# A change to a kernel

A Trainium2 kernel in raw Bass. Each change is traced through the code before it is run; then its result is given, and at the end why.

## The inputs

From the reference program:

~~~python
kernel_name = 'mk_conv_preact_d4_conv_nchw384_r2_eb9fee'
~~~

The reference program's inputs, by name, type and shape:

~~~text
x: float32 [2, 192, 64, 64]
L0_conv_w_qkv: float32 [576, 192]
L0_conv_w_dw3: float32 [576, 1, 3, 3]
L0_conv_w_dw5: float32 [576, 1, 5, 5]
L0_conv_w_dw7: float32 [576, 1, 7, 7]
L0_conv_w_pconv: float32 [576, 1728]
L0_conv_w_proj: float32 [192, 192]
L0_conv_temperature: float32 [8, 1, 1]
L0_conv_attn_scales: float32 [3]
L1_conv_w_qkv: float32 [576, 192]
L2_conv_W_proj: float32 [416, 192]
L2_conv_b_proj: float32 [416]
L2_conv_A_log: float32 [192, 16]
L2_conv_D: float32 [192]
L2_conv_dt_bias: float32 [192]
L2_conv_W_out: float32 [192, 192]
L2_conv_b_out: float32 [192]
L3_conv_w: float32 [192, 1, 7, 7]
L3_conv_b: float32 [192]
~~~

## The kernel

This version passes the check below. Parts that the changes do not touch are left out, as marked.

~~~python
import concourse.bass as bass
from concourse import mybir
from contextlib import ExitStack
F32 = mybir.dt.float32
BF16 = mybir.dt.bfloat16
F16 = mybir.dt.float16
ALU = mybir.AluOpType
ACT = mybir.ActivationFunctionType
AX = mybir.AxisListType.X
B, C, H, W = 2, 192, 64, 64
HW = H * W
HC = C // 2
QKV = 3 * C
HD = 24
HH = HC // HD
EPS_GN = 1e-5
BH = 2 * B
NT = 3
KS = [3, 5, 7]
PHASES = 32
BLOCKS = 128
TAPROWS = 56
YS = 3
# ... lines 24 to 32 stand in the diff
NK = 14
NBLK = B * PHASES
N_STATE = 16
CH = 1024
POOL_STATES = [2, 6, 10, 14]
VECTOR_STATES = [n for n in range(N_STATE) if n not in POOL_STATES]
class Arena:
    def __init__(self, mem, size):
        self.mem, self.size, self.at = mem, size, 0
    def take(self, *dims):
        n = 1
        for d in dims:
            n *= d
        v = self.mem[:, self.at:self.at + n]
        self.at += n
        assert self.at <= self.size, (self.at, self.size)
        if len(dims) == 2:
            v = v.rearrange("p (a b) -> p a b", a=dims[0])
        if len(dims) == 3:
            v = v.rearrange("p (a b c) -> p a b c", a=dims[0], b=dims[1])
        return v
    def take16(self, *dims, dt=BF16):
        n = 1
        for d in dims:
            n *= d
        v = self.mem[:, self.at:self.at + n // 2].bitcast(dt)
        self.at += n // 2
        assert self.at <= self.size
        if len(dims) == 2:
            v = v.rearrange("p (a b) -> p a b", a=dims[0])
        if len(dims) == 3:
            v = v.rearrange("p (a b c) -> p a b c", a=dims[0], b=dims[1])
        return v
# ... lines 66 to 69 left out
def linear(nc, out, wa, wc, o0, t, src, n0, n):
    last = None
    if t < 2:
        lo = 64 * t
        nc.tensor.matmul(out, wa[:, o0:o0 + 128], src[:, t, n0:n0 + n], start=True, stop=False)
        return nc.tensor.matmul(out, wc[lo:lo + 64, o0:o0 + 128], src[lo:lo + 64, 2, n0:n0 + n], start=False, stop=True)
    for b in range(B):
        lo = 64 * b
        nc.tensor.matmul(out[lo:lo + 64], wa[:, o0 + 128:o0 + 192], src[:, b, n0:n0 + n], start=True, stop=False)
    for b in range(B):
        lo = 64 * b
        last = nc.tensor.matmul(out[lo:lo + 64], wc[lo:lo + 64, o0 + 128:o0 + 192], src[lo:lo + 64, 2, n0:n0 + n],
                                start=False, stop=True)
    return last
def build(nc, inp, out):
    with ExitStack() as ctx:
        SIZE = 53100
        mem = ctx.enter_context(nc.sbuf_tensor("mem", [128, SIZE], F32))
        ps = ctx.enter_context(nc.psum_tensor("ps", [128, 8, 512], F32))
        n_sem = [0]
        def sem(name):
            n_sem[0] += 1
            return ctx.enter_context(nc.semaphore(f"{name}_{n_sem[0]}"))
        sem.norm_steps = [0]
        sem.product = [sem(n) for n in ("product_weights_high_part", "product_weights_low_part", "product_x_high_part",
                                        "product_x_low_part", "product_in_psum", "product_added")]
        sem.product_uses = [0, 0]
        sem.attention = [sem(n) for n in ("attn_consts", "attn_chain", "attn_square_sums", "attn_roots", "attn_k_diagonal",
                                          "attn_k_broadcast", "attn_centred", "attn_exp")]
        sem.attention_steps = [0]
        sem.norm = ([sem("norm_x_loaded") for _ in range(NT)], sem("norm_consts"), sem("norm_moments"),
                    sem("norm_vector_chain"), sem("norm_averaged"), sem("norm_rooted"), sem("norm_var_ready"),
# ... lines 102 to 108 stand in the diff
        x2 = dram("x_after_1", [B, C, HW])
        xin = inp["x"].rearrange("b c h w -> b c (h w)")
        xout = out.rearrange("b c h w -> b c (h w)")
        ar = Arena(mem, SIZE)
        ident = ar.take(128)
        gacc = ar.take(BH, 3 * HC)
        attn_w = ar.take(BH, HC)
        stats = ar.take(NT * 8, 6)
        keep = ar.at
        def fresh():
            a = Arena(mem, SIZE)
            a.at = keep
            return a
        layer0_depthwise(nc, sem, fresh(), ps, inp, xin, ident, base_d, d_dram, gacc)
        vpx = mem[:, SIZE - NT * HW:SIZE].bitcast(F16).rearrange("p (a f t c) -> p a f t c", a=2, f=PHASES, t=NT)
        early = Arena(mem, SIZE - NT * HW)
        early.at = early.size - 1400
        vt = mem[:, early.at - NT * HW:early.at].bitcast(F16).rearrange("p (a t n) -> p a t n", a=2, t=NT)
        early = (early.take(HH), early.take(2), early.take(3), early.take(HD, HD), early.take(HD), early.take(2, C),
                 early.take16(128, dt=F16))
        layer0_pointwise(nc, sem, fresh(), ps, inp, d_dram, gacc, vpx, early, ident)
        ar = fresh()
        xt = ar.take(NT, HW)
        keep = ar.at
        layer0_attention(nc, sem, fresh(), ps, inp, vpx, vt, early, ident, gacc, attn_w, xin, xt, stats)
        x2_stored = layer1(nc, sem, fresh(), ps, inp, xt, x2, ident, gacc, attn_w, stats)
        layer2(nc, sem, fresh(), ps, inp, xt, x2, x2_stored, ident, stats)
        layer3(nc, sem, fresh(), ps, inp, xt, xout, planes_d, conv_d, stats)
def group_norm(nc, sem, ar, ps, inp, layer, ident, xt, x_dram=None, dst=None, phased=None, apply=True,
               more_sp=None, more_pool=None, ready_stats=None):
    gm = ar.take(2 * 192)
    stats = ar.take(NT * 8, 6)
    mv = ar.take(NT, 2)
    sq = ar.take(NT, 1)
    gst = ar.take(NT, 2)
    var = ar.take(NT)
# ... lines 145 to 150 left out
    before = sem.norm_steps[0]
    steps = (NT * 8 if ready_stats is None else 0) + NT + 1 + 4 + 7
    sem.norm_steps[0] = before + steps
    stats = stats if ready_stats is None else ready_stats
    dst = xt if dst is None else dst
# ... lines 156 to 159 left out
    with nc.Block() as block:
        @block.sync
        def _(sp):
            if x_dram is not None:
                for t in range(NT):
                    for p0, b, c0, n in pieces(t):
                        sp.dma_start(xt[p0:p0 + n, t, :], x_dram[b, c0:c0 + n, :]).then_inc(loaded[t], 16)
            if L == 0:
                sp.dma_start(ident, inp["ident"]).then_inc(consts, 16)
# ... lines 169 to 176 left out
        def _(dve):
# ... lines 178 to 182 left out
            for t in range(NT):
                if x_dram is not None:
                    dve.wait_ge(loaded[t], 16 * len(pieces(t)))
                for k in range(8 if ready_stats is None else 0):
                    last = nc.vector.bn_stats(stats[:, t * 8 + k, :], xt[:, t, 512 * k:512 * k + 512])
                    last.then_inc(chain, 1)
# ... lines 189 to 217 left out
            elif apply:
                nc.vector.tensor_scalar(dst[:, 0], xt[:, 0], rs[:, 0:1], nb[:, 0:1], ALU.mult, ALU.add).then_inc(normed[0], 1)
                nc.vector.tensor_scalar(dst[:, 1], xt[:, 1], rs[:, 1:2], nb[:, 1:2], ALU.mult, ALU.add).then_inc(normed[1], 1)
        @block.tensor
        def _(pe):
            pe.wait_ge(consts, 16 * (L + 2))
            pe.wait_ge(stat_done, L + 1)
            for t in range(NT):
                last = linear(nc, ps[:, t, 0:2], gm[:, 0:192], gm[:, 192:384], 0, t, mv, 0, 2)
            last.then_inc(averaged, 1)
        @block.scalar
        def _(act):
            act.wait_ge(ready, L + 1)
            nc.scalar.activation(sd, var, ACT.Sqrt).then_inc(rooted, 1)
            act.wait_ge(chain, before + steps)
            if phased is not None:
                for r in range(4):
                    o, x = by_phase(2, r)
                    nc.scalar.activation(o, x, ACT.Identity, bias=nb[:, 2:3], scale=rs[:, 2:3]).then_inc(normed[2], 1)
            elif apply:
                nc.scalar.activation(dst[:, 2], xt[:, 2], ACT.Identity, bias=nb[:, 2:3],
                                     scale=rs[:, 2:3]).then_inc(normed[2], 1)
    return rs, nb
def layer0_depthwise(nc, sem, ar, ps, inp, xin, ident, base_d, d_dram, spare):
    xn = ar.take(NT, HW)
    at = ar.at
    raw = ar.take(NT, HW)
    group_norm(nc, sem, ar, ps, inp, 0, ident, raw, x_dram=xin, phased=xn)
    ar.at = at
# ... lines 247 to 253 stand in the diff
    wh = [ar.take16(2 * WB + MD, dt=F16) for _ in range(2)]
    stg = [ar.take16(2 * BP, 4 * BLOCKS, dt=F16) for _ in range(NSTG)]
    pw = xn.rearrange("p t n -> p (t n)")[:, 0:NK * QKV].bitcast(F16).rearrange("p (a k n) -> p a k n", a=2, k=NK)
    pw32 = xn.rearrange("p t n -> p (t n)")[:, NK * QKV:NK * QKV + NK // 2 * QKV].rearrange("p (k n) -> p k n", n=QKV)
    PW_AT = 28
    base_loaded = sem("l0_base_weights")
    pw_in = sem("l0_pconv_weights_loaded")
# ... lines 261 to 269 stand in the diff
    base_stored = [sem("l0_base_stored") for _ in range(NSTB)]
    w_loaded = [sem("l0_taps_loaded") for _ in range(NTB)]
    w_hi = sem("l0_taps_high_part")
    w_lo = sem("l0_taps_low_part")
    win_loaded = [sem("l0_window_loaded") for _ in range(NWIN)]
    dw_sum = sem("l0_depthwise_in_psum")
    dw_hi = sem("l0_depthwise_high_part")
    dw_lo = sem("l0_depthwise_low_part")
    d_stored = [sem("l0_depthwise_stored") for _ in range(NSTG)]
    def width(m):
        return 64 if m == 4 else 128
    def base_steps(n):
        m, k = n // BP, n % BP
        if m + 1 < NM and k < 4:
            return [(m + 1, 2 * k), (m + 1, 2 * k + 1)]
        return []
    def base_before(n, k):
# ... lines 287 to 297 stand in the diff
        return (w32[n % NTB].rearrange("p (c s) -> p c s", s=TAPS0)[0:64 + TAPROWS, :, 0:MD],
                [wh[n % 2][0:64 + TAPROWS, a * WB:a * WB + WB].rearrange("p (c s) -> p c s", s=YS * MD)[:, :, 2 * MD:3 * MD] for a in range(2)])
    def edge_taps(n, q):
        size, pitch = 8 * (q + 1), MD + PHASES - 8 * (q + 1)
        at = MD + 16 * (0, 1, 3)[q]
        src = w32[n % NTB].rearrange("p (c s) -> p c s", s=TAPS0)[0:64 + TAPROWS, :, at:at + 2 * size]
        dst = [wh[n % 2][0:64 + TAPROWS, a * WB + PHASES * q:a * WB + PHASES * q + WB].rearrange("p (c s) -> p c s", s=YS * MD)
               [:, :, 0:2 * pitch].rearrange("p c (o s) -> p c o s", o=2)[:, :, :, 0:size] for a in range(2)]
        return src.rearrange("p c (o s) -> p c o s", o=2), dst
    NTAP = 4
    def dw_banks(u):
        return 2 + 2 * (u % 3)
    def stg_part(n, k, a):
        return stg[n % NSTG][0:MD, :, 256 * a:256 * a + 256].rearrange("p (t q) n -> p t q n", t=2)[:, :, 2 * k:2 * k + 2]
    def dw_psum(u):
        return ps[0:MD, dw_banks(u):dw_banks(u) + 2, :].rearrange("p t (q n) -> p t q n", q=2)
    with nc.Block() as block:
        @block.sync
        def _(sp):
            def load_taps(n):
                for t in range(2):
                    sp.dma_start(w32[n % NTB][64 * t:64 * t + TAPROWS], inp["wd"][TAPROWS * t:TAPROWS * (t + 1), n * BP * TAPS0:(n + 1) * BP * TAPS0]
                                 ).then_inc(w_loaded[n % NTB], 16)
            def store_base(m, g):
                j = 8 * m + g
# ... lines 323 to 343 stand in the diff
                    sp.dma_start(d_dram[:, QKV * k + 2 * BP * n:QKV * k + 2 * BP * (n + 1)], stg[n % NSTG][PHASES * k:PHASES * (k + 1)]
                                 ).then_inc(d_stored[n % NSTG], 16)
            sp.dma_start(w, inp["wbase"]).then_inc(base_loaded, 16)
            sp.wait_ge(taps_cleared, NTB)
            for n in range(NTB):
# ... lines 349 to 358 stand in the diff
                if n >= 1:
                    store_out(n - 1)
                if n + 2 < NBATCH:
                    if n >= 1:
                        sp.wait_ge(dw_sum, UPB * n)
                    if (n + 2) % BP == 0:
                        wait_stored((n + 2) // BP)
                    load_windows(n + 2)
                if n + NTB < NBATCH:
                    sp.wait_ge(w_lo, NTAP * (n + 1))
                    sp.wait_ge(w_hi, NTAP * (n + 1))
# ... lines 370 to 376 stand in the diff
                        if h:
                            sp.wait_ge(pw_lo, 1)
                        sp.dma_start(pw32, inp["pw"][:, NK // 2 * h:NK // 2 * (h + 1)]).then_inc(pw_in, 16)
            store_out(NBATCH - 1)
            for k in range(NSTG):
                sp.wait_ge(d_stored[k], 48 * (NBATCH // NSTG))
        @block.tensor
        def _(pe):
            def base(m, g):
                if m:
                    pe.wait_ge(base_lo, 2 * (8 * m + g))
                elif g >= 3:
                    pe.wait_ge(base_lo, 2 * (g - 2))
                c0, x = 128 * m, slice(512 * g, 512 * g + 512)
                for b in range(B):
                    nc.tensor.matmul(base_psum(m, g, b), w[:, 0, c0:c0 + width(m)], xn[:, b, x], start=True, stop=False)
                for b in range(B):
                    p = slice(64 * b, 64 * b + 64)
                    nc.tensor.matmul(base_psum(m, g, b), w[p, 1, c0:c0 + width(m)], xn[p, 2, x], start=False, stop=True).then_inc(base_sum, 1)
            def unit(n, k):
                u = UPB * n + k
                if u >= 3:
                    pe.wait_ge(dw_lo, u - 2)
                for pair in (2 * k, 2 * k + 1):
                    for o in (1, 0, 2):
                        lo, hi = 8 * (o == 0), BLOCKS - 8 * (o == 2)
# ... lines 403 to 413 stand in the diff
            for g in range(8):
                base(0, g)
            for n in range(NBATCH):
                for k in range(UPB):
# ... lines 418 to 424 stand in the diff
        @block.scalar
# ... lines 426 to 437 stand in the diff
                    act.wait_ge(dw_sum, UPB * (n - 1))
                else:
                    act.wait_ge(taps_cleared, NTB + 2 * (n + 1))
                src, dst = dense_taps(n)
                nc.scalar.copy(dst[0], src).then_inc(w_hi, 1)
                for q in range(3):
                    src, dst = edge_taps(n, q)
                    nc.scalar.copy(dst[0], src).then_inc(w_hi, 1)
            def unit(n, k):
                u = UPB * n + k
                act.wait_ge(dw_sum, u + 1)
                if k == 0 and n >= NSTG:
                    act.wait_ge(d_stored[n % NSTG], 48 * (n // NSTG))
                nc.scalar.copy(stg_part(n, k, 0), dw_psum(u)).then_inc(dw_hi, 1)
            taps(0)
            for g in range(8):
                base(0, g)
            for n in range(NBATCH):
                for k in range(UPB):
                    for m, g in base_before(n, k):
                        base(m, g)
                    unit(n, k)
                    if k == 1 and n + 1 < NBATCH:
                        taps(n + 1)
                if n in (PW_AT + 1, PW_AT + 4):
                    h = (n - PW_AT) // 3
                    act.wait_ge(pw_in, 16 * (h + 1))
# ... lines 465 to 481 stand in the diff
                nc.gpsimd.tensor_tensor(dst[1], src, dst[0], ALU.subtract).then_inc(w_lo, 1)
# ... lines 483 to 504 stand in the diff
                dve.wait_ge(dw_hi, u + 1)
                nc.vector.tensor_tensor(stg_part(n, k, 1), dw_psum(u), stg_part(n, k, 0), ALU.subtract).then_inc(dw_lo, 1)
            for k in range(NTB):
                nc.vector.memset(w32[k][32:64], 0.0).then_inc(taps_cleared, 1)
            for k in range(2):
                for a in range(2):
                    nc.vector.memset(wh[k][:, a * WB:a * WB + WB + MD * a].bitcast(F32), 0.0).then_inc(taps_cleared, 1)
            for g in range(8):
                base(0, g)
            for n in range(NBATCH):
                for k in range(UPB):
                    for m, g in base_before(n, k):
                        base(m, g)
                    unit(n, k)
                if n in (PW_AT + 2, PW_AT + 5):
                    h = (n - PW_AT) // 3
                    dve.wait_ge(pw_hi, h + 1)
                    half = slice(NK // 2 * h, NK // 2 * (h + 1))
                    nc.vector.tensor_tensor(pw[:, 1, half], pw32, pw[:, 0, half], ALU.subtract).then_inc(pw_lo, 1)
def layer0_pointwise(nc, sem, ar, ps, inp, d_dram, gacc, vpx, early, ident):
    NSLOT = 3
    pw = ar.take16(2, NK, QKV, dt=F16)
    dbuf = ar.take16(NSLOT, NK * 1024, dt=F16)
# ... lines 528 to 534 left out
    NJ = PHASES // 2
    HALF = QKV // 2
# ... lines 537 to 540 left out
    sem.loads = [(d_loaded[k % NSLOT][k // NSLOT], 48 * ((NJ - 1 - k % NSLOT) // NSLOT + 1)) for k in range(2 * NSLOT)]
# ... lines 542 to 547 left out
    sem.wproj = sem("l0_wproj_loaded")
# ... lines 549 to 551 left out
    with nc.Block() as block:
        @block.sync
        def _(sp):
            for j in range(NJ):
                if j >= NSLOT:
                    sp.wait_ge(acc_done, 4 * (j - NSLOT + 1))
                for f in range(2):
                    src, dst = d_dram[2 * j + f], dbuf[:, j % NSLOT, :, 512 * f:512 * f + 512]
                    sp.dma_start(dst[:, 0:NK - 1], src[0:128 * (NK - 1)].rearrange("(k p) n -> p k n", p=128)).then_inc(d_loaded[j % NSLOT][f], 16)
                    for h in range(2):
                        sp.dma_start(dst[64 * h:64 * h + 64, NK - 1], src[128 * (NK - 1):3 * QKV]).then_inc(d_loaded[j % NSLOT][f], 16)
# ... lines 563 to 570 left out
        def _(pe):
# ... lines 572 to 584 left out
            def gram(i):
# ... lines 586 to 588 left out
                for h in range(2):
                    ins = nc.tensor.matmul(ps[0:HC, 4 + b, HC * h:HC * h + HC], x[:, h * HC:(h + 1) * HC], x[:, C + h * HC:C + (h + 1) * HC],
                                           start=(f == 0 and h == 0), stop=(f == PHASES - 1), skip_group_check=True)
# ... lines 592 to 601 left out
            for b in range(B):
                for x in range(2):
                    for h in range(2):
                        c0 = C * x + HC * h
                        ins = nc.tensor.matmul(ps[0:HC, 6, 4 * x + 2 * b + h:4 * x + 2 * b + h + 1], sqsum[:, b, c0:c0 + HC], ones,
# ... lines 607 to 625 left out
        def _(act):
            nc.scalar.copy(ident16, ident)
            for i in range(NBLK):
# ... lines 629 to 633 left out
                nc.scalar.copy(qkv[:, i % 2, 0:HALF], ps[:, bank, 0:HALF])
                nc.scalar.copy(qkv[:, i % 2, HALF:2 * C], ps[:, bank + 1, 0:2 * C - HALF])
                main, rest = v_parts(i)
                nc.scalar.copy(main[:, 0], ps[:, bank + 1, 2 * C - HALF:2 * C - HALF + 128])
                nc.scalar.copy(rest[:, 0], ps[:, bank + 1, 2 * C - HALF + 128:HALF]).then_inc(qkv_out, 1)
            act.wait_ge(gram_sum, NBLK)
            nc.scalar.copy(gacc[0:HC, :, HC:2 * HC].rearrange("p (b h) c -> p b h c", b=B),
                           ps[0:HC, 4:6, 0:2 * HC].rearrange("p b (h c) -> p b h c", h=2))
            act.wait_ge(norm_sum, 1)
            nc.scalar.copy(gacc[0:HC, 0, 0:2 * BH], ps[0:HC, 6, 0:2 * BH])
def layer0_attention(nc, sem, ar, ps, inp, vpx, vt, early, ident, gacc, attn_w, xin, xt, stats):
    x_loaded = sem("l0_x_loaded")
    bm, temp, scl, tri, order, wp, ident16 = early
    attention(nc, sem, ar, ps, inp, ident, gacc, attn_w, 0, (bm, temp, scl, tri, order), (xt, xin, x_loaded), (vpx, vt, ident16))
    mm = ar.take(3 * C)
    m_sum = sem("l0_m_in_psum")
    with nc.Block() as block:
# ... lines 651 to 660 left out
        def _(act):
            act.wait_ge(m_sum, 1)
            nc.scalar.copy(mm.rearrange("p (b c) -> p b c", b=3), ps[:, 0:3, 0:C])
# ... lines 664 to 668 left out
def attention(nc, sem, ar, ps, inp, ident, gacc, attn_w, layer, constants, load=None, turn=None):
# ... lines 670 to 692 left out
    ar.at = at
# ... lines 694 to 697 left out
    with nc.Block() as block:
        @block.sync
        def _(sp):
            if load is not None:
                for t in range(NT):
                    for p0, b, c0, n in pieces(t):
                        sp.dma_start(load[0][p0:p0 + n, t, :], load[1][b, c0:c0 + n, :]).then_inc(load[2], 16)
        @block.tensor
        def _(pe):
            def turned(i):
                f0, t = 4 * (i // NT), i % NT
                if i >= NT:
                    pe.wait_ge(v_out, i - NT + 1)
                for a in range(2):
                    for q in range(4):
                        ins = nc.tensor.matmul(ps[:, 2 + 2 * t + a, 128 * q:128 * q + 128], vpx[:, a, f0 + q, t], ident16,
# ... lines 714 to 720 left out
            for i in range(NT, NT * PHASES // 4 if layer == 0 else NT):
                turned(i)
        @block.scalar
        def _(act):
            def out_of_psum(i):
                act.wait_ge(v_sum, i + 1)
                g, t = i // NT, i % NT
                nc.scalar.copy(vt[:, :, t, 512 * g:512 * g + 512], ps[:, 2 + 2 * t:4 + 2 * t, :]).then_inc(v_out, 1)
# ... lines 729 to 734 left out
            for i in range(3 * NT, NT * PHASES // 4 if layer == 0 else 3 * NT):
                out_of_psum(i)
        @block.vector
        def _(dve):
# ... lines 739 to 746 left out
            idb = bc(ident[P_, 0:HC].unsqueeze(1), [HC, BH, HC])
            if layer == 0:
                step(V.tensor_copy(ssq[P_].rearrange("p x b -> p (x b)"), gacc[P_, 0, 0:2 * BH]))
            for x, lo in ((0, 0), (1, 2 * HC)) if layer else ():
                step(V.tensor_tensor(tmp[P_], gacc[P_, :, lo:lo + HC], idb, ALU.mult))
# ... lines 752 to 758 left out
            step(V.tensor_tensor(sc[P_], gacc[P_, :, HC:2 * HC], ps[P_, 0, 0:BH * HC].rearrange("p (a c) -> p a c", a=BH), ALU.mult))
# ... lines 760 to 779 left out
            for k, top in enumerate(parts):
# ... lines 781 to 789 left out
                dst = wsum if k == 0 else em
                step(V.tensor_tensor(dst[P_], em[P_], bc(se[P_].unsqueeze(2), [HC, BH, HD]), ALU.mult))
# ... lines 792 to 797 left out
def product_block(nc, sem, ar, ps, tag, src, w, ia, ic, xt, stats, x_from=None, x_to=None, x_wait=None, bias=None,
# ... lines 799 to 801 left out
    w16 = [ar.take16(w.free_size(), dt=F16) for _ in range(2)]
    if parts is None:
        x16 = [ar.take16(2 * NT, 512, dt=F16).rearrange("p (s t) n -> p s t n", s=2) for _ in range(2)]
# ... lines 805 to 809 left out
    sem.product_uses[0] = use + 1
    sem.product_uses[1] = splits + (parts is None)
# ... lines 812 to 817 left out
    def operand(xa, t, k):
        return x16[k % 2][:, xa, t] if parts is None else parts[xa][:, t, 512 * k:512 * k + 512]
# ... lines 820 to 822 left out
    with nc.Block() as program:
        @program.sync
        def _(sp):
            if x_from is not None:
                sp.wait_ge(x_wait[0], x_wait[1])
            for h in range(4):
                s = slice(1024 * h, 1024 * h + 1024)
                if x_from is not None:
                    if h >= 2:
                        sp.wait_ge(added, q0 + 2 * NT * (h - 1))
                    for t in range(NT):
                        for p0, b, c0, n in pieces(t):
                            sp.dma_start(xr[p0:p0 + n, h % 2, t], x_from[b, c0:c0 + n, s]).then_inc(loaded[h % 2], 16)
                elif x_to is not None:
                    sp.wait_ge(added, q0 + 2 * NT * (h + 1))
                    for t in range(NT):
                        for p0, b, c0, n in pieces(t):
                            sp.dma_start(x_to[b, c0:c0 + n, s], xt[p0:p0 + n, t, s]).then_inc(stored, 16)
        @program.tensor
        def _(pe):
# ... lines 843 to 845 left out
            for k in range(NK):
# ... lines 847 to 855 left out
                for t in range(2):
                    for n, (a, xa) in enumerate(PASSES):
                        nc.tensor.matmul(out[t], w16[a][:, ia[t]:ia[t] + 128], operand(xa, t, k), start=(n == 0), stop=False)
                for n, (a, xa) in enumerate(PASSES):
                    for t in range(2):
                        p = slice(64 * t, 64 * t + 64)
                        ins = nc.tensor.matmul(out[t], w16[a][p, ic:ic + 128], operand(xa, 2, k)[p], start=False, stop=(n == 2))
# ... lines 863 to 865 left out
                for n, (a, xa) in enumerate(PASSES):
                    for b in range(B):
                        nc.tensor.matmul(out[64 * b:64 * b + 64], w16[a][:, ia[b] + 128:ia[b] + C], operand(xa, b, k), start=(n == 0), stop=False)
                for n, (a, xa) in enumerate(PASSES):
                    for b in range(B):
                        p = slice(64 * b, 64 * b + 64)
                        ins = nc.tensor.matmul(out[p], w16[a][p, ic + 128:ic + C], operand(xa, 2, k)[p], start=False, stop=(n == 2))
                ins.then_inc(summed, 1)
        @program.scalar
        def _(act):
            def high(k):
                if k >= 2:
                    act.wait_ge(summed, q0 + NT * (k - 1))
                nc.scalar.copy(x16[k % 2][:, 0], src[:, :, 512 * k:512 * k + 512]).then_inc(x_hi, 1)
# ... lines 880 to 895 left out
        def _(pool):
            for k in range(NK if parts is None else 0):
                pool.wait_ge(x_hi, k0 + k + 1)
                nc.gpsimd.tensor_tensor(x16[k % 2][:, 1], src[:, :, 512 * k:512 * k + 512], x16[k % 2][:, 0], ALU.subtract).then_inc(x_lo, 1)
# ... lines 900 to 925 left out
def layer1(nc, sem, ar, ps, inp, xt_, x2, ident, gacc, attn_w, stats):
    xn = ar.take(NT, HW)
    at = ar.at
    group_norm(nc, sem, ar, ps, inp, 1, ident, xt_, dst=xn, ready_stats=stats)
    ar.at = at
# ... lines 931 to 950 left out
    with nc.Block() as block:
# ... lines 952 to 958 left out
        def _(pe):
            for k in range(NB + 1):
                if k < NB:
                    if k >= 2:
                        pe.wait_ge(tout, k - 1)
                    for m, t in enumerate(SRC):
                        ins = nc.tensor.transpose(ps[:, k % 2, 128 * m:128 * m + 128], xn[:, t, 128 * k:128 * k + 128], ident)
# ... lines 966 to 978 left out
            for b in range(B):
                for rb, _, c0, n in parts(b):
                    for kb in range(2):
                        kn = 64 if kb else 128
                        ins = nc.tensor.matmul(ps[0:n, 4 + 2 * b + rb, 0:2 * C], xx[0:kn, 2 * b + kb, c0:c0 + n],
# ... lines 984 to 1002 left out
        def _(act):
            for k in range(NB):
                act.wait_ge(tsum, k + 1)
                nc.scalar.copy(xt[:, k % 2, :], ps[:, k % 2, 0:2 * C]).then_inc(tout, 1)
            act.wait_ge(xxsum, 1)
            nc.scalar.copy(xx.rearrange("p (b r) c -> p b r c", b=B)[:, :, 0, :],
                           ps[:, 2, 0:2 * C].rearrange("p (b c) -> p b c", b=B)).then_inc(xxout, 1)
            nc.scalar.copy(xx.rearrange("p (b r) c -> p b r c", b=B)[0:64, :, 1, :],
                           ps[0:64, 3, 0:2 * C].rearrange("p (b c) -> p b c", b=B)).then_inc(xxout, 1)
            act.wait_ge(tts, 1)
            nc.scalar.copy(tt.rearrange("p (b r) c -> p b r c", b=B)[:, :, 0, :],
                           ps[:, 4:8, 0:2 * C].rearrange("p (b r) c -> p b r c", b=B)[:, :, 0, :])
            nc.scalar.copy(tt.rearrange("p (b r) c -> p b r c", b=B)[0:64, :, 1, :],
                           ps[0:64, 4:8, 0:2 * C].rearrange("p (b r) c -> p b r c", b=B)[:, :, 1, :]).then_inc(tto, 1)
            act.wait_ge(gsum, 1)
            nc.scalar.copy(gacc[0:HC, :, 0:2 * HC], ps[0:HC, 0:4, 0:2 * HC])
            nc.scalar.copy(gacc[0:HC, :, 2 * HC:3 * HC], ps[0:HC, 4:8, 0:HC])
    ar.at = at + 2 * 2 * C + B * 2 * C + 2 * 2 * C + B * 2 * 2 * C + 2 * C + HH
    attention(nc, sem, ar, ps, inp, ident, gacc, attn_w, 1, (bm1,))
# ... lines 1022 to 1029 left out
    with nc.Block() as block:
        @block.tensor
        def _(pe):
            for bh in range(BH):
                ins = nc.tensor.transpose(ps[0:HC, 0, bh * HC:(bh + 1) * HC], attn_w[0:HC, bh, :], ident[0:HC, 0:HC])
# ... lines 1035 to 1044 left out
        def _(act):
            act.wait_ge(a_sum, 1)
            nc.scalar.copy(awt[0:HC], ps[0:HC, 0, 0:BH * HC].rearrange("p (a c) -> p a c", a=BH)).then_inc(a_out, 1)
            act.wait_ge(m_sum, 1)
            nc.scalar.copy(ma, ps[:, 1:3, 0:C])
            for b in range(B):
                nc.scalar.copy(mc[64 * b:64 * b + 64], ps[64 * b:64 * b + 64, 3 + b, 0:C]).then_inc(m_out, 1)
    return product_block(nc, sem, ar, ps, "l1", xn, mm, (0, C), 2 * C, xt_, stats, x_to=x2)
def layer2(nc, sem, ar, ps, inp, xt, x2, x2_stored, ident, stats):
# ... lines 1054 to 1062 left out
    b3 = ar.take16(HW)
    hs = ar.take(N_STATE)
    bc_d = nc.dram_tensor("l2_bc", [B, 2 * N_STATE, HW], F32).ap()
# ... lines 1066 to 1070 left out
    ar.at = at
    w16 = [ar.take16(2, NPR, dt=F16) for _ in range(2)]
    x16 = [ar.take16(2 * NT, 512, dt=F16).rearrange("p (s t) n -> p s t n", s=2) for _ in range(2)]
    assert ar.at <= ring_at
    ar.at = ring_at
# ... lines 1076 to 1082 left out
    ar.at = at
# ... lines 1084 to 1086 left out
    def load_weights(sp):
        sp.dma_start(stage[0:96], inp["sel2"]).then_inc(sel_loaded, 16)
        for dst, src in ((wst[:, 0], inp["w2a"]), (wst[:, 1], inp["w2c"]), (woa, inp["wo2a"]), (woc, inp["wo2c"]),
                          (cols[:, 0:15], inp["cols2"]), (na, inp["alog2"]), (bias_s, inp["bcbias2"])):
            sp.dma_start(dst, src).then_inc(loaded, 16)
# ... lines 1092 to 1096 left out
    group_norm(nc, sem, norm_at, ps, inp, 2, ident, xt, more_sp=load_weights, more_pool=convert_selector, ready_stats=stats)
# ... lines 1098 to 1129 left out
    with nc.Block() as block:
# ... lines 1131 to 1147 left out
        def _(pe):
# ... lines 1149 to 1159 left out
            for k in range(NK2):
# ... lines 1161 to 1163 left out
                def by_image(i, c0):
                    out = bank(i)
                    for n, (a, xa) in enumerate(PASSES):
                        for b in range(B):
                            nc.tensor.matmul(out[64 * b:64 * b + 64], w16[a][:, 0, c0:c0 + 64], x[:, xa, b], start=(n == 0), stop=False)
                    for n, (a, xa) in enumerate(PASSES):
                        for b in range(B):
                            p = slice(64 * b, 64 * b + 64)
                            ins = nc.tensor.matmul(out[p], w16[a][p, 1, c0:c0 + 64], x[p, xa, 2], start=False, stop=(n == 2))
                    ins.then_inc(summed, 1)
                def two_tiles(i, c0):
                    for t in range(2):
                        for n, (a, xa) in enumerate(PASSES):
                            nc.tensor.matmul(bank(i + t), w16[a][:, 0, c0:c0 + 128], x[:, xa, t], start=(n == 0), stop=False)
                    for n, (a, xa) in enumerate(PASSES):
                        for t in range(2):
                            p = slice(64 * t, 64 * t + 64)
                            ins = nc.tensor.matmul(bank(i + t), w16[a][p, 1, c0:c0 + 128], x[p, xa, 2], start=False, stop=(n == 2))
# ... lines 1182 to 1198 left out
        def _(act):
            def high(k):
                if k >= 2:
                    act.wait_ge(summed, NOUT * (k - 1))
                nc.scalar.copy(x16[k % 2][:, 0], xn[:, :, 512 * k:512 * k + 512]).then_inc(x_hi, 1)
            def out(k, i, dst, bias):
                act.wait_ge(summed, NOUT * k + i + 1)
                nc.scalar.activation(dst[:, 512 * k:512 * k + 512], ps[:, (NOUT * k + i) % 8, :], ACT.Identity, bias=bias, scale=1.0 / WSCALE
# ... lines 1207 to 1266 left out
    ar.at = ring_at
# ... lines 1268 to 1287 left out
    py = ps[:, 6:8, :]
# ... lines 1289 to 1292 left out
    def vector_count(t, j, n):
        return len(VECTOR_STATES) * (j + NCH * t) + VECTOR_STATES.index(n) + 1
    def pool_count(t, j, n):
        return len(POOL_STATES) * (j + NCH * t) + POOL_STATES.index(n) + 1
# ... lines 1297 to 1300 left out
    def pool_slot(n):
        return POOL_STATES.index(n) % 2
    with nc.Block() as block:
        @block.sync
        def _(sp):
            def spread(dst, row, t, j, done):
                for h in range(2):
                    b = t if t < 2 else h
                    sp.dma_start(dst[64 * h:64 * h + 64], bc_d[b, row, j * CH:j * CH + CH].partition_broadcast(64)).then_inc(done, 16)
# ... lines 1310 to 1323 left out
        def _(pe):
# ... lines 1325 to 1330 left out
            def accumulate(t, j, n):
# ... lines 1332 to 1334 left out
                for a in range(2):
                    ins = nc.tensor.matmul(py[:, a, :], ident, hh[:, n % 4, 512 * a:512 * a + 512],
# ... lines 1337 to 1353 left out
        def _(act):
            def keep_state(t, j, n):
                act.wait_ge(scan_done, count(t, j, n) + 3)
                nc.scalar.copy(hs[:, n:n + 1], hh[:, n % 4, CH - 1:CH]).then_inc(carried, 1)
# ... lines 1358 to 1362 left out
            def chunk(t, j, first=False, last=False):
                for n in range(N):
# ... lines 1365 to 1385 left out
                    if last and t + 1 < NT:
# ... lines 1387 to 1394 left out
            for t in range(NT):
# ... lines 1396 to 1402 left out
                chunk(t, NCH - 1, last=True)
# ... lines 1404 to 1419 left out
        def _(dve):
# ... lines 1421 to 1446 left out
            def chunk(t, j, first=False, last=False):
                for n in range(N):
# ... lines 1449 to 1453 left out
                    if n == 1 and not first:
                        add_y(t, j, halves(y[:, t, bass.ds((j - 1) * CH, CH)]), 2 * t + 1 + last)
# ... lines 1456 to 1460 left out
                    if last and t + 1 < NT:
# ... lines 1462 to 1466 left out
            for t in range(NT):
# ... lines 1468 to 1472 left out
                chunk(t, NCH - 1, last=True)
            add_y(NT - 1, NCH, halves(y[:, NT - 1, HW - CH:HW]), 2 * NT)
    ar.at = at
    bo = cols[:, 0:15].rearrange("p (t k) -> p t k", t=NT)[:, :, 4]
    product_block(nc, sem, ar, ps, "l2", y, wo, (0, 0), C, xt, stats, x_from=x2, x_wait=x2_stored, bias=bo)
def layer3(nc, sem, ar, ps, inp, xt, xout, planes_d, conv_d, stats):
# ... lines 1479 to 1482 left out
    M3 = PHASES
    WC = BP * YS * M3
    pl = ar.take16(2, TAPROWS * 2 * PLANE, dt=F16)
    cv = pl.rearrange("p a n -> p (a n)").bitcast(F32)[:, 0:NT * HW].rearrange("p (t n) -> p t n", t=NT)
    pl = pl.rearrange("p a (c r h n) -> p a c r h n", r=4, h=2, n=PLANE)
    wh = ar.take16(2, NB3 * WC, dt=F16)
    at = ar.at
    win = ar.take16(NW, BP, PITCH, dt=F16)
    end = ar.at
    ar.at = at
    w32 = [ar.take(3 * WC) for _ in range(2)]
    ar.at = max(ar.at, end)
# ... lines 1495 to 1526 left out
    def grid(v):
        return v.rearrange("p c r h (y x) -> p (c r h) y x", x=8)[:, :, 1:17]
    def flat(v):
        return v.rearrange("p f (y x) -> p f y x", x=8)
    def taps_of(n, q, o, t, a):
        c0 = (n * BP + q) * YS * M3 + o * M3
        return wh[64 * t:64 * t + TAPROWS, a, c0:c0 + M3]
    def bank(n):
        return 2 * (n % 4)
    def load_taps(sp, i):
        sp.dma_start(w32[i % 2][0:64 + TAPROWS], inp["wd3"][:, 3 * WC * i:3 * WC * (i + 1)]).then_inc(tap_in[i % 2], 16)
# ... lines 1538 to 1541 left out
    with nc.Block() as block:
        @block.sync
        def _(sp):
            sp.dma_start(bias, inp["b3"]).then_inc(bias_in, 16)
            for t in range(NT):
# ... lines 1547 to 1551 left out
                for p0, b, c0, n in pieces(t):
                    sp.dma_start(planes_d[b, c0:c0 + n].rearrange("c f n -> c (f n)"),
# ... lines 1554 to 1558 left out
            for n in range(NB3):
# ... lines 1560 to 1563 left out
                for t in range(2):
                    for b in range(B):
                        c0 = CB * n + BP * t
                        sp.dma_start(win[64 * t:64 * t + TAPROWS, n % NW, :, 2 * PLANE * b:2 * PLANE * b + 2 * PLANE],
                                     planes_d[b, c0:c0 + BP].rearrange("c f n -> f c n")).then_inc(win_in[n % NW], 16)
# ... lines 1569 to 1571 left out
            for t in range(NT):
# ... lines 1573 to 1575 left out
                for p0, b, c0, n in pieces(t):
                    sp.dma_start(cv[p0:p0 + n, t], conv_d[b, c0:c0 + n]).then_inc(conv_in[t], 16)
            for t in range(NT):
                for h in range(2):
                    s = slice(HW // 2 * h, HW // 2 * (h + 1))
                    sp.wait_ge(added, 8 * t + 4 * h + 4)
                    for p0, b, c0, n in pieces(t):
                        sp.dma_start(xout[b, c0:c0 + n, s], xt[p0:p0 + n, t, s]).then_inc(out_stored, 16)
            sp.wait_ge(out_stored, 128)
        @block.tensor
        def _(pe):
            for n in range(NB3):
# ... lines 1588 to 1593 left out
                for h in range(2):
                    for o in range(YS):
                        for i, (a, xa) in enumerate(((0, 0), (1, 0), (0, 1))):
                            for j in range(4):
                                for t in range(2):
                                    x = win[64 * t:64 * t + TAPROWS, n % NW, 4 * h + j].rearrange("p (b h n) -> p b h n", b=B, h=2)
                                    out = ps[M3 * j:M3 * j + M3, bank(n) + t, 256 * h:256 * h + 256].rearrange("p (b n) -> p b n", b=B)
                                    ins = nc.tensor.matmul(out, taps_of(n, 4 * h + j, o, t, a), x[:, :, xa, 8 * o:8 * o + 128],
# ... lines 1602 to 1605 left out
        def _(act):
# ... lines 1607 to 1612 left out
            def taps(i):
                act.wait_ge(tap_in[i % 2], 16 * (i // 2 + 1))
                nc.scalar.copy(wh[0:64 + TAPROWS, 0, 3 * WC * i:3 * WC * (i + 1)], w32[i % 2][0:64 + TAPROWS]).then_inc(tap_hi, 1)
            def shift_right(t):
                k = t % 2
                act.wait_ge(x_lo, 4 * (t + 1))
                nc.scalar.copy(grid(pl[:, k, 8:11])[:, :, :, 1:8], grid(pl[:, k, 5:8])[:, :, :, 0:7]).then_inc(shifted, 1)
# ... lines 1620 to 1626 left out
            for n in range(NB3):
# ... lines 1628 to 1630 left out
                nc.scalar.copy(stg[:, n % NSTG, :].rearrange("p (t n) -> p t n", t=2), ps[:, bank(n):bank(n) + 2, :]).then_inc(conv_out, 1)
                act.wait_ge(conv_out, n + 1)
                for b in range(B):
                    dst = conv_d[b, CB * n:CB * n + CB].rearrange("(g j) (f n) -> (j f) g n", j=4, f=M3)
                    act.dma_start(dst, stg[:, n % NSTG, :].rearrange("p (g b n) -> p g b n", g=4, b=B)[:, :, b]).then_inc(conv_stored[n % NSTG], 16)
        @block.gpsimd
        def _(pool):
            def taps(i):
                pool.wait_ge(tap_hi, i + 1)
                s = slice(3 * WC * i, 3 * WC * (i + 1))
                q = slice(0, 64 + TAPROWS)
                nc.gpsimd.tensor_tensor(wh[q, 1, s], w32[i % 2][q], wh[q, 0, s], ALU.subtract).then_inc(tap_lo, 1)
# ... lines 1643 to 1645 left out
        def _(dve):
# ... lines 1647 to 1661 left out
            for t in range(NT):
# ... lines 1663 to 1671 left out
                V.tensor_copy(grid(pl[:, k, 11:14])[:, :, :, 0:7], grid(pl[:, k, 0:3])[:, :, :, 1:8]).then_inc(shifted, 1)
# ... lines 1673 to 1687 left out
def layouts(v):
    import numpy as np
    f = np.float32
    o = {"x": v["x"], "ident": np.eye(128, dtype=f)}
# ... lines 1692 to 1700 left out
    wd = np.zeros((2, TAPROWS, QKV // 2, TAPS0), f)
    place = {(1, q, ro): 32 * q + 8 * ro for q in range(3) for ro in range(4)}
    for q in range(3):
        for m in range(q + 1):
            place[0, q, m] = MD + 16 * (0, 1, 3)[q] + 8 * m
            place[2, q, 3 - q + m] = MD + 16 * (0, 1, 3)[q] + 8 * (q + 1) + 8 * m
    rows = [(0, p, r) for p in range(8) for r in range(4)]
    rows += [(-1, p, r) for p in (5, 6, 7) for r in range(4)] + [(1, p, r) for p in (0, 1, 2) for r in range(4)]
    for n, (s, p, r) in enumerate(rows):
        for o_, q, po, ro in np.ndindex(YS, 3, 8, 4):
            dy, dx, k = 4 * (o_ - 1) + r - ro, 8 * s + p - po, KS[q] // 2
            if max(abs(dy), abs(dx)) <= k:
                for t in range(2):
                    wd[t, n, :, place[o_, q, ro] + po] = dws[q].reshape(-1, 2, BP, *dws[q].shape[1:])[:, t, :, dy + k, dx + k].reshape(-1)
    o["wd"] = wd.reshape(2 * TAPROWS, QKV // 2 * TAPS0)
    pT = v["L0_conv_w_pconv"].T
    pT = np.concatenate([pT, pT[-64:]], 0)
    o["pw"] = pT.reshape(NK, 128, QKV).transpose(1, 0, 2)
# ... lines 1719 to 1743 left out
    w3 = v["L3_conv_w"][:, 0].reshape(C // (2 * BP), 2, BP, 7, 7)
    wd3 = np.zeros((64 + TAPROWS, C // (2 * BP), BP, YS, PHASES), f)
# ... lines 1746 to 1751 left out
    o["wd3"] = wd3.reshape(64 + TAPROWS, C // 2 * YS * PHASES)
    o["b3"] = packed_vec(v["L3_conv_b"])
    return o
def kernel(**inputs):
# ... lines 1756 to 1760 left out
    for name, a in layouts({k: np.asarray(a) for k, a in inputs.items()}).items():
        a = np.ascontiguousarray(a)
        arrays[f"in_{name}"] = a
        aps[name] = nc.dram_tensor(f"in_{name}", a.shape, mybir.dt.from_np(a.dtype), kind="ExternalInput").ap()
    res = nc.dram_tensor("out_0", (B, C, H, W), F32, kind="ExternalOutput").ap()
# ... lines 1766 to 1768 left out
~~~

## The check

Each version is built for the chip and then run in the instruction-level simulator with its race detector on. The run must end, and the outputs must be finite and agree with the reference within bounds. A version can fail by a data race, a semaphore race, a deadlock, NaN or inf, wrong values, a read of memory that it has not written, or a refusal by the build. The simulator fills memory that was never written with NaN and refuses most reads of bytes that still belong to an earlier tile. The race detector takes semaphore waits and drains, with what follows from them, as order. Queue order serves between TensorE's matmuls and transposes, except in the row-tile case below; on another engine it does not order a compute instruction's write after an earlier compute instruction's read, whatever the distance. It also counts as data races, when nothing orders them, two engines on one PSUM bank and 32-partition quadrant, reads included; two matmuls from different row tiles of one tiling mode into one bank and quadrant; and two Pool instructions in which different Q7 cores both read or both write the same 16 partitions, the cores being counted from each operand's start partition. A wait on an engine's compute instruction covers its earlier compute instructions. Most reads of SBUF or PSUM bytes last written under another tensor's name are refused, padding included.

## Change 1, to the kernel above

~~~diff
--- before.py
+++ after.py
@@ -24,9 +24,9 @@
 MD = 3 * PHASES
 PLANE = 18 * 8
 PITCH = 4 * PLANE
-PITCH0 = 4 * BLOCKS
+PLANE0 = 16 * 9
+PITCH0 = 4 * PLANE0
 TAPS0 = 2 * MD
-SHIFTED = [0, 1, 2, 5, 6, 7]
 BP = 8
 UPB = BP // 2
 NBATCH = QKV // (2 * BP)
@@ -102,7 +102,7 @@
                     [sem("norm_tile_done") for _ in range(NT)])
         def dram(name, shape):
             return nc.dram_tensor(name, shape, F32).ap()
-        base_d = nc.dram_tensor("base_phases", [TAPROWS, QKV, PITCH0], F16).ap()
+        base_d = nc.dram_tensor("base_phases", [PHASES, QKV, PITCH0], F16).ap()
         d_dram = nc.dram_tensor("depthwise_out", [PHASES, 3 * QKV, 4 * BLOCKS], F16).ap()
         planes_d = nc.dram_tensor("l3_planes", [B, C, TAPROWS, 2 * PLANE], F16).ap()
         conv_d = dram("l3_conv", [B, C, HW])
@@ -247,7 +247,6 @@
     NM, NSTB, NWIN, NSTG, NTB = 5, 4, 3, 3, 3
     w = spare.rearrange("p a c -> p (a c)").rearrange("p (a c) -> p a c", a=2)
     stb = ar.take16(NSTB, 4, PITCH0, dt=F16)
-    ext = ar.take16(len(SHIFTED), 4, PITCH0, dt=F16)
     win = ar.take16(NWIN, BP, PITCH0, dt=F16)
     WB = BP * YS * MD
     w32 = [ar.take(BP * TAPS0) for _ in range(NTB)]
@@ -261,9 +260,8 @@
     pw_hi = sem("l0_pconv_weights_high")
     pw_lo = sem("l0_pconv_weights_low")
     taps_cleared = sem("l0_taps_cleared")
-    ext_cleared = sem("l0_shifted_cleared")
-    ext_done = sem("l0_base_shifted")
-    ext_stored = [sem("l0_shifted_stored") for _ in SHIFTED]
+    pads_cleared = sem("l0_base_pads_cleared")
+    win_cleared = sem("l0_windows_cleared")
     base_sum = sem("l0_base_in_psum")
     base_hi = sem("l0_base_high_part")
     base_lo = sem("l0_base_low_part")
@@ -287,11 +285,8 @@
         steps = base_steps(n)
         return steps[k // 2:k // 2 + 1] if k % 2 == 0 else []
     def stb_part(m, g, a, b):
-        return stb[0:width(m), (8 * m + g) % NSTB, :, BLOCKS * (2 * a + b):BLOCKS * (2 * a + b) + BLOCKS]
-    def shifts_to(m, g):
-        return len(SHIFTED) * m + sum(q <= g for q in SHIFTED)
-    def grid(v):
-        return v.rearrange("p r (h y x) -> p (r h) y x", h=4, x=8)
+        plane = stb[0:width(m), (8 * m + g) % NSTB, :, PLANE0 * (2 * a + b):PLANE0 * (2 * a + b) + PLANE0]
+        return plane.rearrange("p r (y x) -> p r y x", x=9)[:, :, :, 1:9]
     def base_psum(m, g, b):
         return ps[0:width(m), (2 * (g % 3) if m == 0 else 0) + b, :]
     def dense_taps(n):
@@ -323,21 +318,18 @@
                 sp.wait_ge(base_lo, 2 * j + 2)
                 sp.dma_start(base_d[4 * g:4 * g + 4, 128 * m:128 * m + width(m)].rearrange("r c n -> c r n"),
                              stb[0:width(m), j % NSTB]).then_inc(base_stored[j % NSTB], 16)
-            def store_shifted(m, g):
-                if g in SHIFTED:
-                    row = 32 + 4 * (g - 5) if g >= 5 else 44 + 4 * g
-                    sp.wait_ge(ext_done, shifts_to(m, g))
-                    sp.dma_start(base_d[row:row + 4, 128 * m:128 * m + width(m)].rearrange("r c n -> c r n"),
-                                 ext[0:width(m), SHIFTED.index(g)]).then_inc(ext_stored[SHIFTED.index(g)], 16)
             def wait_stored(m):
                 for slot in range(NSTB):
                     sp.wait_ge(base_stored[slot], 32 * (m + 1))
-                for slot in range(len(SHIFTED)):
-                    sp.wait_ge(ext_stored[slot], 16 * (m + 1))
             def load_windows(n):
                 slot, c0 = n % NWIN, 2 * BP * n
                 for t in range(2):
-                    sp.dma_start(win[64 * t:64 * t + TAPROWS, slot], base_d[:, c0 + BP * t:c0 + BP * t + BP]).then_inc(win_loaded[slot], 16)
+                    src = base_d[:, c0 + BP * t:c0 + BP * t + BP].rearrange("f c n -> f (c n)")
+                    dst = win[64 * t:64 * t + TAPROWS, slot].rearrange("f c n -> f (c n)")
+                    last = BP * PITCH0
+                    sp.dma_start(dst[0:32], src).then_inc(win_loaded[slot], 16)
+                    sp.dma_start(dst[32:44, 1:last], src[20:32, 0:last - 1]).then_inc(win_loaded[slot], 16)
+                    sp.dma_start(dst[44:56, 0:last - 1], src[0:12, 1:last]).then_inc(win_loaded[slot], 16)
             def store_out(n):
                 sp.wait_ge(dw_lo, UPB * (n + 1))
                 for k in range(3):
@@ -349,10 +341,8 @@
                 load_taps(n)
             for g in range(8):
                 store_base(0, g)
-                if g:
-                    store_shifted(0, g - 1)
-            store_shifted(0, 7)
             wait_stored(0)
+            sp.wait_ge(win_cleared, 1)
             for n in range(2):
                 load_windows(n)
             for n in range(NBATCH):
@@ -370,7 +360,6 @@
                     load_taps(n + NTB)
                 for m, g in base_steps(n):
                     store_base(m, g)
-                    store_shifted(m, g)
                 for h in range(2):
                     if n == PW_AT + 3 * h:
                         sp.wait_ge(base_sum, 2 * 8 * NM)
@@ -403,11 +392,11 @@
                         for i, (a, xa) in enumerate(((0, 0), (1, 0), (0, 1))):
                             for t in range(2):
                                 p = slice(64 * t, 64 * t + TAPROWS)
-                                x = win[p, n % NWIN, pair, 2 * BLOCKS * xa:2 * BLOCKS * xa + 2 * BLOCKS]
-                                x = x.rearrange("p (b n) -> p b n", b=B)[:, :, lo + 8 * (o - 1):hi + 8 * (o - 1)]
+                                x = win[p, n % NWIN, pair, 2 * PLANE0 * xa:2 * PLANE0 * xa + 2 * PLANE0]
+                                x = x.rearrange("p (b y x) -> p b y x", b=B, x=9)[:, :, lo // 8 + o - 1:hi // 8 + o - 1, 1:9]
                                 out = ps[0:MD, dw_banks(u) + t, 256 * (pair % 2):256 * (pair % 2) + 256]
                                 c0 = a * WB + YS * MD * pair + MD * (0, 2, 1)[o]
-                                ins = nc.tensor.matmul(out.rearrange("p (b n) -> p b n", b=B)[:, :, lo:hi], wh[n % 2][p, c0:c0 + MD], x,
+                                ins = nc.tensor.matmul(out.rearrange("p (b y x) -> p b y x", b=B, x=8)[:, :, lo // 8:hi // 8], wh[n % 2][p, c0:c0 + MD], x,
                                                        start=(o == 1 and i == 0), stop=(o == 2 and i == 2), skip_group_check=True)
                 ins.then_inc(dw_sum, 1)
             pe.wait_ge(base_loaded, 16)
@@ -418,7 +407,7 @@
                     for m, g in base_before(n, k):
                         base(m, g)
                     if k == 0:
-                        pe.wait_ge(win_loaded[n % NWIN], 32 * (n // NWIN + 1))
+                        pe.wait_ge(win_loaded[n % NWIN], 96 * (n // NWIN + 1))
                         pe.wait_ge(w_hi, NTAP * (n + 1))
                         pe.wait_ge(w_lo, NTAP * (n + 1))
                     unit(n, k)
@@ -426,12 +415,13 @@
         def _(act):
             def base(m, g):
                 j = 8 * m + g
+                if j == 0:
+                    act.wait_ge(pads_cleared, 1)
                 for b in range(B):
                     act.wait_ge(base_sum, 2 * j + b + 1)
                     if b == 0 and j >= NSTB:
                         act.wait_ge(base_stored[j % NSTB], 16 * (j // NSTB))
-                        act.wait_ge(ext_done, shifts_to((j - NSTB) // 8, (j - NSTB) % 8))
-                    nc.scalar.copy(stb_part(m, g, 0, b), base_psum(m, g, b).rearrange("p (r n) -> p r n", r=4)).then_inc(base_hi, 1)
+                    nc.scalar.copy(stb_part(m, g, 0, b), base_psum(m, g, b).rearrange("p (r y x) -> p r y x", r=4, x=8)).then_inc(base_hi, 1)
             def taps(n):
                 act.wait_ge(w_loaded[n % NTB], 32 * (n // NTB + 1))
                 if n >= 2:
@@ -465,17 +455,6 @@
                     nc.scalar.copy(pw[:, 0, NK // 2 * h:NK // 2 * (h + 1)], pw32).then_inc(pw_hi, 1)
         @block.gpsimd
         def _(pool):
-            def shift(m, g):
-                if g in SHIFTED:
-                    pool.wait_ge(base_lo, 2 * (8 * m + g) + 2)
-                    if m:
-                        pool.wait_ge(ext_stored[SHIFTED.index(g)], 16 * m)
-                    src, dst = grid(stb[0:width(m), (8 * m + g) % NSTB]), grid(ext[0:width(m), SHIFTED.index(g)])
-                    if g >= 5:
-                        src, dst = src[:, :, :, 0:7], dst[:, :, :, 1:8]
-                    else:
-                        src, dst = src[:, :, :, 1:8], dst[:, :, :, 0:7]
-                    nc.gpsimd.tensor_copy(dst, src).then_inc(ext_done, 1)
             def split_taps(n):
                 pool.wait_ge(w_hi, NTAP * (n + 1))
                 src, dst = dense_taps(n)
@@ -483,22 +462,18 @@
                 for q in range(3):
                     src, dst = edge_taps(n, q)
                     nc.gpsimd.tensor_tensor(dst[1], src, dst[0], ALU.subtract).then_inc(w_lo, 1)
-            nc.gpsimd.memset(ext.rearrange("p s r n -> p (s r n)").bitcast(F32), 0.0).then_inc(ext_cleared, 1)
+            nc.gpsimd.memset(stb.rearrange("p s r n -> p (s r n)").bitcast(F32), 0.0).then_inc(pads_cleared, 1)
+            nc.gpsimd.memset(win.rearrange("p s c n -> p (s c n)").bitcast(F32), 0.0).then_inc(win_cleared, 1)
             split_taps(0)
-            pool.wait_ge(ext_cleared, 1)
-            for g in range(8):
-                shift(0, g)
             for n in range(NBATCH):
                 if n + 1 < NBATCH:
                     split_taps(n + 1)
-                for m, g in base_steps(n):
-                    shift(m, g)
         @block.vector
         def _(dve):
             def base(m, g):
                 for b in range(B):
                     dve.wait_ge(base_hi, 2 * (8 * m + g) + b + 1)
-                    nc.vector.tensor_tensor(stb_part(m, g, 1, b), base_psum(m, g, b).rearrange("p (r n) -> p r n", r=4),
+                    nc.vector.tensor_tensor(stb_part(m, g, 1, b), base_psum(m, g, b).rearrange("p (r y x) -> p r y x", r=4, x=8),
                                             stb_part(m, g, 0, b), ALU.subtract).then_inc(base_lo, 1)
             def unit(n, k):
                 u = UPB * n + k
~~~

### Trace

1. The diff in order.
   - Constants: PLANE0 = 144, PITCH0 rises from 512 to 576, SHIFTED goes.
   - `base_d` shrinks from 56 to 32 rows.
   - `ext` is removed from the arena.
   - Semaphores `ext_*` go; `pads_cleared` and `win_cleared` come.
   - `stb_part` becomes a 9-wide grid view at columns 1:9; `shifts_to` and `grid` go.
   - SP: `store_shifted` and its waits go; `load_windows` issues three DMAs per t instead of one; a wait on `win_cleared` is added.
   - PE: moving and output patterns become b, y, x; the `win_loaded` wait becomes 96 per round.
   - ACT: waits on `pads_cleared` at j = 0; the `ext_done` wait goes.
   - Pool: `shift` goes; memsets of `stb` and `win` replace that of `ext`.
   - DVE: the base subtraction uses the new view.

2. Space. `stb` grows from 4096 to 4608 words and `win` from 6144 to 6912, while `ext` gave back 6·4·512/2 = 6144 words. The net is a fall of 4864 words, so the arena has more room than before.

3. View shapes. `stb` is [128, 4, 4, 576]. For a = 1, b = 1 the plane is 432:576, giving y = 16, x = 9, and 1:9 keeps 8 columns. `base_psum` has 512 columns, read as r = 4, y = 16, x = 8. The shapes agree at [w, 4, 16, 8]. The strides are 576, 9, 1, which is three free dims. `stg_part` already gives ScalarE and VectorE three free dims that do not merge (t, q, n with a 256-of-512 row). The start is an odd fp16 element, and the Trainium skill's SBUF page asks only for a multiple of the element size. The VectorE instruction has one PSUM input and one SBUF input. Legal.

4. Who writes the pads of `stb` before the store reads them? `nc.gpsimd.memset(stb...)` fills all 128 partitions and all four slots, 9216 fp16 = 4608 fp32 words, then increments `pads_cleared`. ACT waits for it at j = 0 before its first copy. DVE waits `base_hi`, and SP waits `base_lo` before `store_base`, so both follow from that wait. Later copies touch only 1:9 of each row, so the pads stay zero for j = 4 up to 39. The memset waits on nothing, and ACT's preceding `taps(0)` needs only loads and the DVE clearing, so no cycle forms.

5. Reuse of an `stb` slot without the `ext_done` wait. That wait protected the Pool's reads of `stb`, which are gone. The last reader is the store DMA. At j = 4 ACT waits `base_stored[0]` ≥ 16, at j = 39 `base_stored[3]` ≥ 144; one store per slot is in flight. DVE's low part comes after ACT's `base_hi`. Closed.

6. Is all of `base_d` written? Group g writes rows 4g:4g+4, g = 0..7, hence 32 rows; m = 0..4 covers 4·128 + 64 = 576 channels; all 576 columns of each come from `stb`. `wait_stored(m)` needs 32·(m+1) per slot, and each m stores 8 groups over 4 slots, two of 16 each. Batches 8m to 8m+7 use channels of m, and the wait stands at (n+2) % 8 == 0. Every row read has landed.

7. Are the shifted rows the right pixels? In `layouts`, rows 32 to 43 are (s = -1, p = 5, 6, 7), rows 44 to 55 are (s = 1, p = 0, 1, 2). Base row index is 4p + r, so p = 5..7 is 20:32 and p = 0..2 is 0:12, as in the DMAs. With s = -1 the value at x must come from x-1: `dst[32:44, 1:last]` takes `src[20:32, 0:last - 1]`, a shift by one flat element. Grid column 1 takes source column 0, a zero pad. With s = 1, column 8 takes the next row's column 0, again a pad; at y = 15 it takes position 0 of the next plane or channel, also a pad.

8. What remains at the ends? `last` = 4608. Element 0 of rows 32 to 43 is not loaded; it lies in column 0, which no matmul reads. Element 4607 of rows 44 to 55 is not loaded but is read: last pair, a = 1, b = 1, y = 15, x = 8. Is it initialised? The Pool memset covers all three slots (13824 fp16 = 6912 words), and no load writes that element afterwards, so it is zero for each of the 36 batches.

9. Order of memset and loads. SP executes `sp.wait_ge(win_cleared, 1)` before `load_windows(0)`. All later loads are issued by SP behind this wait. The three destinations 0:32, 32:44, 44:56 of each t are disjoint partitions, stepped through dim 0 alone. Each row is at most 9216 contiguous bytes, far from the descriptor limit the DMA page names.

10. Semaphore count. Each load makes 2·3 = 6 DMAs of 16, so 96. Batch 0 waits 96, batch 3 on slot 0 waits 192, batch 35 on slot 2 waits 96·12 = 1152. Can a later load fill an earlier count? Load 3 is issued in trip n = 1 after `dw_sum` ≥ 4, by which time PE has passed batch 0's wait. Load 37 does not exist, since n + 2 < 36. In general load n+2 uses the slot of batch n-1, and `dw_sum` ≥ 4n means all its matmuls are finished. Both the write-after-read and the semaphore order hold.

11. Matmul patterns. o = 1: lo = 0, hi = 128, y 0:16 into 0:16. o = 0: lo = 8, input y 0:15 into output 1:16. o = 2: hi = 120, input 1:16 into 0:15. Free sizes are 2·16·8 = 256 or 2·15·8 = 240 on both sides. The moving strides 144, 9, 1 are three free dims, within the 4-D operand layout the SBUF page describes. The output remains inside 256 columns of one bank, two t in two banks as before. `start` still falls on o = 1, covering every column.

12. Pool neighbours. The two memsets write separate bytes, and all operands of `split_taps` and the memsets start at partition 0, so the Q7 core mapping is equal. With `shift` gone, does `split_taps(n+1)` run too early? It waits `w_hi` ≥ 4(n+2), and ACT gives that only after `taps_cleared` or `dw_sum` for the `wh` slot. `taps_cleared` covers `wh` for the first two. Nothing relied on the removed waits.

13. Leftovers. No printed line still names `ext`, `SHIFTED` or `shifts_to`; `layer3` defines its own `grid`. The `stb` and `win` memsets reuse the norm's `raw` region after its block, whose closing order the kernel already relies on.

14. Weighing. No fault was met. The riskiest new access is the matmul's read of element 4607 in rows 44 to 55, closed by the Pool memset of `win` with SP's `sp.wait_ge(win_cleared, 1)`. A small doubt remains over the builder's handling of the three-dim moving pattern. The version is expected to pass.

Verdict before the run: it passes the check (chance of passing: 88 in 100).

### Result

The version passed the check. It also gave the right result on a Trainium2 chip.

## Why change 1 passed

A near version produced NaN or inf:

~~~text
NonfiniteError: base_phases has 12 nan elements, 0.021701388888888888%
~~~

From that version to this one (the hunks that bear on the fault; 3 others are left out):

~~~diff
--- before.py
+++ after.py
@@ -103,6 +103,5 @@
         def dram(name, shape):
             return nc.dram_tensor(name, shape, F32).ap()
-        base_flat = nc.dram_tensor("base_phases", [PHASES * QKV * PITCH0], F16).ap()
-        base_d = base_flat.rearrange("(f c n) -> f c n", f=PHASES, c=QKV)
+        base_d = nc.dram_tensor("base_phases", [PHASES, QKV, PITCH0], F16).ap()
         d_dram = nc.dram_tensor("depthwise_out", [PHASES, 3 * QKV, 4 * BLOCKS], F16).ap()
         planes_d = nc.dram_tensor("l3_planes", [B, C, TAPROWS, 2 * PLANE], F16).ap()
@@ -325,7 +325,10 @@
                 slot, c0 = n % NWIN, 2 * BP * n
                 for t in range(2):
-                    for row, f0, nf, shift in ((0, 0, 32, 0), (32, 20, 12, -1), (44, 0, 12, 1)):
-                        src = base_flat[f0 * QKV * PITCH0 + shift:(f0 + nf) * QKV * PITCH0 + shift].rearrange("(f c n) -> f c n", f=nf, c=QKV)
-                        sp.dma_start(win[64 * t + row:64 * t + row + nf, slot], src[:, c0 + BP * t:c0 + BP * t + BP]).then_inc(win_loaded[slot], 16)
+                    src = base_d[:, c0 + BP * t:c0 + BP * t + BP].rearrange("f c n -> f (c n)")
+                    dst = win[64 * t:64 * t + TAPROWS, slot].rearrange("f c n -> f (c n)")
+                    last = BP * PITCH0
+                    sp.dma_start(dst[0:32], src).then_inc(win_loaded[slot], 16)
+                    sp.dma_start(dst[32:44, 1:last], src[20:32, 0:last - 1]).then_inc(win_loaded[slot], 16)
+                    sp.dma_start(dst[44:56, 0:last - 1], src[0:12, 1:last]).then_inc(win_loaded[slot], 16)
             def store_out(n):
                 sp.wait_ge(dw_lo, UPB * (n + 1))
@@ -340,4 +343,5 @@
                 store_base(0, g)
             wait_stored(0)
+            sp.wait_ge(win_cleared, 1)
             for n in range(2):
                 load_windows(n)
@@ -460,4 +464,5 @@
                     nc.gpsimd.tensor_tensor(dst[1], src, dst[0], ALU.subtract).then_inc(w_lo, 1)
             nc.gpsimd.memset(stb.rearrange("p s r n -> p (s r n)").bitcast(F32), 0.0).then_inc(pads_cleared, 1)
+            nc.gpsimd.memset(win.rearrange("p s c n -> p (s c n)").bitcast(F32), 0.0).then_inc(win_cleared, 1)
             split_taps(0)
             for n in range(NBATCH):
~~~

The easiest break is the one-element shift at the ends of a window. Here the DMA keeps inside one batch's channels: `dst[32:44, 1:last]` takes `src[20:32, 0:last - 1]`, with `last` = 8·576 = 4608. The one element left out of each shifted row is safe. Element 0 of rows 32 to 43 lies in a pad column that no matmul reads. Element 4607 of rows 44 to 55 is read, and the Pool memset of `win`, with `sp.wait_ge(win_cleared, 1)`, makes it zero.

The near version sliced `base_flat` with `shift` -1. For batch 0, t = 0, rows 20 to 31, each first element is then the last element of channel 575 in the row before. Channel 575 belongs to m = 4, while only `wait_stored(0)` has passed, so it is unwritten. That is 12 elements, one per row, in 12·8·576 = 55296 read, or 0.0217 %, as the message states. The message names no instruction, but this count fits that load exactly. The value lands in an unused pad, so the run stopped at the read itself.

The rule comes from the check: never-written memory holds NaN, and a version can fail by reading it.

The trace in hindsight. The forecast was right. Steps 7 and 8 decided it: the shift stays between 0 and 4608, and the two omitted elements are an unread pad and a zeroed one. Step 6 supplies the other half, that every channel of the batch is stored first. Recounted: 9216 and 13824 fp16, element 7·576 + 432 + 143 = 4607, 96 per load, 1152 for batch 35, and a net fall of 4864 words all hold. Step 13 rests partly on left-out lines and on the block's closing order. The result settles step 14's doubt about the three-dim moving pattern, on the simulator and on the chip.

To carry over. When a padded buffer is read at a shift of one element, find which block the first and last elements fall in and whether it is already written, even if the value is never used; if the ends are cut off instead, check who initialises the element left unloaded.
